# A change to a kernel

A Trainium2 kernel in raw Bass. Each change is traced through the code before it is run; then its result is given, and at the end why.

## The inputs

From the reference program:

~~~python
kernel_name = 'mk_vit_tower_d1_tok_img256_r4_731083'
~~~

The reference program's inputs, by name, type and shape:

~~~text
x: float32 [64, 1, 224, 224]
L0_tok_weight: float32 [1600, 64]
L0_tok_bias: float32 [64]
L0_attn_w_qkv: float32 [192, 64]
L0_attn_b_qkv: float32 [192]
L0_attn_w_proj: float32 [64, 64]
L0_attn_b_proj: float32 [64]
L0_attn_scale: float32 []
L0_attn_riem_scale: float32 []
L0_attn_grassman_scale: float32 []
L0_attn_bn_gamma: float32 [24]
L0_attn_bn_beta: float32 [24]
L0_attn_bn_mean: float32 [24]
L0_attn_bn_var: float32 [24]
L0_attn_conv_w: float32 [8, 24]
L0_attn_conv_b: float32 [8]
L0_ffn_router_w1: float32 [64, 32]
L0_ffn_router_b1: float32 [32]
L0_ffn_router_w2: float32 [32, 6]
L0_ffn_router_b2: float32 [6]
L0_ffn_expert_w1: float32 [6, 64, 64]
L0_ffn_expert_b1: float32 [6, 64]
L0_ffn_expert_w2: float32 [6, 64, 64]
L0_ffn_expert_b2: float32 [6, 64]
L0_ffn_expert_w3: float32 [6, 64, 64]
L0_ffn_expert_b3: float32 [6, 64]
~~~

## The kernel

This version passes the check below. Parts that the changes do not touch are left out, as marked.

~~~python
from contextlib import ExitStack
import concourse.bass as bass
from concourse import mybir
B, IMG = 64, 224
PH, PW, SH, SW = 64, 25, 64, 12
NH = (IMG - PH) // SH + 1
NW = (IMG - PW) // SW + 1
N = NH * NW
C, H = 64, 8
D = C // H
E, RH = 6, 32
EPS = 1e-5
PAIRS = B // 2
COLS = PAIRS * N
GROUPS = 4
GP = PAIRS // GROUPS
GN = GP * N
NC4 = 4
NI = 8
QB = (N + NI - 1) // NI
HI = H * NI
QM = (QB + 1) * NI
XW = SW * (NW - 1) + PW
SP = GP // 2
SN = SP * N
STEPS = 2 * GROUPS
STRIPS = SP * NH
PER = NW + 2
RAWS, ROWS = 3, 2
XG = STRIPS * PER * SW
HS = STRIPS // 2
EN = HS * NW
BG = 2 * XG
DVE_PHASES = (8, 8, 8, 8, 8, 8, 8, 8)
GRAM_BANKS = [7, 6] * 8
SELECT_BANK, COLUMN_BANK, KEY_BANKS = (0, 6), (1, 7), ((0, 1), (6, 7))
WO = (PW + 1) // 2
TOK = WO * C
TT = 2 * N
VW = H * 4 * D
BESIDE = 10
LATE, LATE_AT = 9, 11
T2 = PAIRS // 2
BP = PAIRS // 2
BT = T2 // 2
EW = 2 * E
ROUTE_LOGITS = 3
ROUTE_TOP = ROUTE_LOGITS + 3 + 3 * (E - 1) + 2
ROUTE_ALL = ROUTE_TOP + 5
# ... lines 50 to 59 left out
COL, NCOLS = _columns()
VEC = {n: i for i, n in enumerate(
# ... lines 62 to 64 left out
def vit_tower_kernel(nc, x, wpack, out):
    f32 = mybir.dt.float32
    f32r = mybir.dt.float32r
    ALU = mybir.AluOpType
    ACT = mybir.ActivationFunctionType
    AX = mybir.AxisListType.X
    ds = bass.ds
    with ExitStack() as ctx:
        def sb(name, shape, dtype=f32):
            return ctx.enter_context(nc.sbuf_tensor(name, shape, dtype))
        PS = ctx.enter_context(nc.psum_tensor("banks", [128, 8 * 512], f32))
        bank = [PS[:, 512 * i:512 * (i + 1)] for i in range(8)]
        def bank_pair(i, rows, n):
            return PS[0:rows, 512 * i:512 * (i + 2)].rearrange("p (r c) -> p r c", r=2)[:, :, 0:n]
        W = sb("weights", [128, NCOLS - TOK])
        taps = sb("taps", [128, 2 * TOK])
        def w(name, rows=128):
            a, b = COL[name]
            return W[0:rows, a - TOK:b - TOK]
        def tap(u, r):
            a = (0 if u % 2 == r else TOK) + (u // 2) * C
            return taps[64 * r:64 * r + 64, a:a + C]
        def vec(name, rows=128, n=1):
            a = COL["vec"][0] - TOK + VEC[name]
            return W[0:rows, a:a + n]
# ... lines 90 to 94 left out
        KBD = sb("kbd", [128, PAIRS * 2 * N])
        VBD = sb("vbd", [128, PAIRS * VW])
# ... lines 97 to 118 left out
        wdram = [nc.dram_tensor(f"weight_rows_{g}_dram", (EW, GN), f32, kind="Internal").ap() for g in range(GROUPS)]
# ... lines 120 to 123 left out
        def raw(e):
            return pixels_sb[0][:, (e % RAWS) * XG:(e % RAWS + 1) * XG]
        def phases(g):
            return pixels_sb[1][:, (g % ROWS) * BG:(g % ROWS + 1) * BG].rearrange("p (u s k c) -> p u s k c", u=SW, s=2, k=2)
        at = [0]
        def part(b, n):
            a = at[0]
            at[0] += n
            assert at[0] <= (RAWS * XG, ROWS * BG)[b], at[0]
            return pixels_sb[b][:, a:a + n]
# ... lines 134 to 159 left out
        NR = 2 * E * BT
# ... lines 161 to 163 left out
        S = {n: ctx.enter_context(nc.semaphore(n)) for n in """
# ... lines 165 to 172 left out
            rh_mm rh_done lg_mm lg_done lt_mm route route_exp wt_mm wt_done
            swapped l1 h1_done l2 h2a_done h2b_act h2b_dve wrows_out wsp_in0 wsp_in1 scaled third outt_done out_tr tiles_out stored
            """.split()}
        block = ctx.enter_context(nc.Block())
        outf = out[:, :, :].rearrange("b n c -> (b n) c")
        def gcols(g):
            return slice(g * GN, (g + 1) * GN)
        SHARED = 8
        def output_bank(g):
            return bank[(5, 5, 6, 7)[g]]
        def slot(buf, g):
            return buf[:, (g % 2) * GN:(g % 2 + 1) * GN]
# ... lines 185 to 192 left out
        def norm_parts(buf, g, tag=""):
            a = (GROUPS * (tag == "2") + g) * 8
            return buf[:, a:a + 8]
# ... lines 196 to 244 left out
        def _(pool):
# ... lines 246 to 262 left out
            def inverse_std(g, tag=""):
                pool.wait_ge(S[f"eps{tag}_s"], g + 1)
                pool.tensor_tensor(norm_parts(rstd, g, tag), norm_parts(var_eps, g, tag), minus_half[0:TT, 0:8],
                                   ALU.pow).then_inc(S[f"pow{tag}_s"], 1)
                pool.wait_ge(S[f"pow{tag}_s"], g + 1)
# ... lines 268 to 276 left out
            def keys(b):
                for g in (2 * b, 2 * b + 1):
                    pool.wait_ge(S["k_done"], g + 1)
                    pool.tensor_copy(kbd[:, g * GP:(g + 1) * GP, 0, :],
                                     k_sb[:, gcols(g)].rearrange("p (a n) -> p a n", n=N)).then_inc(S["kbd_k"], 1)
# ... lines 282 to 291 left out
            def second_products():
                pool.wait_ge(S["sel_cp"], 1)
                pool.wait_ge(S["z_mm"], 1)
                J = D // 2
# ... lines 296 to 357 left out
        def steady(step, lo, hi):
            for s in range(lo, hi):
                step(s, s % 2, True)
        @block.scalar
        def _(act):
            def squares_ln(g):
                act.wait_ge(S["cen_mm"], g + 1)
                if g >= 2:
                    act.wait_ge(S["var_mm"], g - 1)
                nc.scalar.activation(slot(sq, g), bank[2][:, 0:GN], ACT.Square).then_inc(S["sq_done"], 1)
            def squares_ln2(g):
                act.wait_ge(S["xc2_done"], g + 1)
                if g >= 2:
                    act.wait_ge(S["var2_mm"], g - 1)
                nc.scalar.activation(slot(sq, g), slot(xc, g), ACT.Square).then_inc(S["sq2_done"], 1)
            def center(g):
                if g >= 2:
                    act.wait_ge(S["xn_done"], g - 1)
                nc.scalar.activation(slot(xc, g), bank[2][:, 0:GN], ACT.Copy).then_inc(S["xc_done"], 1)
            def load_table(i, function):
                nc.scalar.activation(spare[:, i:i + 1], minus_half[:, 0:1], function, scale=-1.0).then_inc(S["table"], 1)
            def pivot_roots(b):
                act.wait_ge(S["pivots"], b + 1)
                nc.scalar.activation(small[:, 32:64], small[:, 0:32], ACT.Sqrt).then_inc(S["qr_pow"], 1)
            def act_copy(dst, src):
                return nc.scalar.activation(dst, src, ACT.Copy)
            def sort(e):
                to_phases(act, act_copy, e, DVE_PHASES[e], SW, "sort_a")
# ... lines 386 to 395 left out
            def queries(g):
                act.wait_ge(S["q_mm"], g + 1)
                nc.scalar.activation(q_sb[:, gcols(g)], bank[4][:, 0:GN], ACT.Identity,
                                     bias=vec("bq")).then_inc(S["q_done"], 1)
            def keys(g):
                act.wait_ge(S["k_mm"], g + 1)
                nc.scalar.activation(k_sb[:, gcols(g)], bank[5][:, 0:GN], ACT.Identity,
                                     bias=vec("bk")).then_inc(S["k_done"], 1)
# ... lines 404 to 411 left out
            def qk_tokens(t):
                act.wait_ge(S["tok_tr"], t + 1)
                if t >= 2:
                    act.wait_ge(S["gram_mm"], t - 1)
                nc.scalar.activation(qk_tok[t % 2], bank[4 + t % 2][0:N, :], ACT.Copy).then_inc(S["qk_tok_done"], 1)
            def grass_keys(b):
                for g in (2 * b, 2 * b + 1):
                    act.wait_ge(S["kp_mm"], g + 1)
                    nc.scalar.activation(kbd[:, g * GP:(g + 1) * GP, 1, :],
                                         bank[KEY_BANKS[b][g % 2]][:, 0:GN].rearrange("p (a n) -> p a n", n=N),
                                         ACT.Copy).then_inc(S["kp_done"], 1)
# ... lines 423 to 464 left out
            keys(3)
            qk_tokens(12)
            qk_tokens(13)
            grass_keys(0)
            qk_tokens(14)
            qk_tokens(15)
            def squares(s, u, wait):
                if wait:
                    act.wait_ge(S["mix"], s - 1)
                act.wait_ge(S["dots"], s + 1)
                src = bank_pair(0, 128, 8 * N)
                e = er[u][:, 0:8 * N].rearrange("p (g c n) -> p g c n", g=2, n=N)
                r = er[u][:, 8 * N:24 * N].rearrange("p (g c) -> p g c", g=2)
                nc.scalar.activation(e, src.rearrange("p g (c k n) -> p g c k n", k=2, n=N)[:, :, :, 0, :],
                                     ACT.Copy).then_inc(S["sq3"], 1)
                nc.scalar.activation(r, src, ACT.Square).then_inc(S["sq3"], 1)
            def exponentials(s, u, wait):
                act.wait_ge(S["sub_s"], s + 1)
                if wait:
                    act.wait_ge(S["tr_s"], s - 1)
                dst = pr[u][:, :].rearrange("p (c g n) -> p (c g) n", g=2, n=64)[:, :, 0:N]
                nc.scalar.activation(dst, tb[u].rearrange("p (a n) -> p a n", n=N),
                                     ACT.Exp).then_inc(S["exp_s"], 1)
            def keys_out(s, u, wait):
                act.wait_ge(S["tr_s"], s + 1)
                if wait:
                    act.wait_ge(S["av_s"], s - 1)
                nc.scalar.activation(pts[u][0:64 + N, :].rearrange("p (h x i) -> p x h i", h=H, i=NI)[:, 0:QB],
                                     bank[4][0:64 + N, 0:QB * HI].rearrange("p (x h i) -> p x h i", x=QB, h=H),
                                     ACT.Copy).then_inc(S["pt_s"], 1)
            def values_out(s):
                act.wait_ge(S["av_s"], s + 1)
                nc.scalar.activation(stash[:, s * 2 * N:(s + 1) * 2 * N].rearrange("p (k n) -> p k n", k=2),
                                     bank[5][:, 0:128].rearrange("p (k n) -> p k n", k=2)[:, :, 0:N], ACT.Copy).then_inc(S["stash_s"], 1)
            def step(s, u, steady=False):
                if steady or 3 <= s < PAIRS + 3:
                    keys_out(s - 3, 1 - u, steady or s >= 5)
                if steady or 2 <= s < PAIRS + 2:
                    exponentials(s - 2, u, steady or s >= 4)
                if steady or s < PAIRS:
                    squares(s, u, steady or s >= 2)
                if 3 <= s < LATE + 3:
                    values_out(s - 3)
            def swap_halves():
                act.wait_ge(S["w_late"], 16)
                b2 = W[:, COL["vec"][0] - TOK + VEC["b2_0"]:COL["vec"][0] - TOK + VEC["b2_0"] + 3]
                for half in range(2):
                    r, other = slice(64 * half, 64 * half + 64), slice(64 * (1 - half), 64 * (1 - half) + 64)
                    nc.scalar.activation(w3s[r, :], w("w3")[other, :], ACT.Copy).then_inc(S["swapped"], 1)
                    nc.scalar.activation(b2s[r, :], b2[other, :], ACT.Copy).then_inc(S["swapped"], 1)
                act.wait_ge(S["swapped"], 4)
            def projection_weights():
                act.wait_ge(S["wproj_mm"], 1)
                nc.scalar.activation(wproj[:, :], bank[6][:, 0:128], ACT.Copy).then_inc(S["wproj_done"], 1)
                nc.scalar.activation(bproj[:, :], bank[6][:, 128:129], ACT.Identity, bias=vec("bproj")).then_inc(S["wproj_done"], 1)
            def router_hidden(b):
                for g in (2 * b, 2 * b + 1):
                    act.wait_ge(S["rh_mm"], g + 1)
                    nc.scalar.activation(slot(rh, g)[0:2 * RH], bank[6 + g % 2][0:2 * RH, 0:GN], ACT.Relu,
                                         bias=vec("br1", 2 * RH)).then_inc(S["rh_done"], 1)
            def router_logits(b):
                for g in (2 * b, 2 * b + 1):
                    act.wait_ge(S["lg_mm"], g + 1)
                    if g >= 2:
                        act.wait_ge(S["lt_mm"], 1)
                    nc.scalar.activation(slot(lg, g)[0:2 * E], bank[6 + g % 2][0:2 * E, 0:GN], ACT.Identity,
                                         bias=vec("br2", 2 * E)).then_inc(S["lg_done"], 1)
            def router_exp(b, k):
                act.wait_ge(S["route"], b * ROUTE_ALL + (ROUTE_LOGITS, ROUTE_TOP)[k])
                nc.scalar.activation(rt[(1, 5)[k]][0:TT, :], rt[(0, 4)[k]][0:TT, :], ACT.Exp).then_inc(S["route_exp"], 1)
            def weights_out(b):
                for g in (2 * b, 2 * b + 1):
                    act.wait_ge(S["wt_mm"], g + 1)
                    if g >= 2:
                        act.wait_ge(S["third"], 3 * (g - 1))
                        act.wait_ge(S["wrows_out"], 32)
                    nc.scalar.activation(slot(wt, g), bank[6 + g % 2][0:EW, 0:GN], ACT.Copy).then_inc(S["wt_done"], 1)
            def hidden_first(m):
                act.wait_ge(S["l1"], m + 1)
                if m >= 2:
                    act.wait_ge(S["l2"], m - 1)
                nc.scalar.activation(h1[m % 2].rearrange("p (i n) -> p i n", i=2), bank_pair(0, 128, GN), ACT.Relu,
                                     bias=vec(f"b1_{m % 3}")).then_inc(S["h1_done"], 1)
            def hidden_second(m):
                g, j = divmod(m, 3)
                act.wait_ge(S["l2"], m + 1)
                if g >= 2:
                    act.wait_ge(S["third"], 3 * (g - 1))
                lo, hi = slice(0, 64), slice(64, 128)
                a, b = h2[2 * (g % 2)], h2[2 * (g % 2) + 1]
                cols = slice(j * GN, (j + 1) * GN)
                nc.scalar.activation(a[lo, cols], bank[2][lo, 0:GN], ACT.Relu, bias=vec(f"b2_{j}")[lo]).then_inc(S["h2a_done"], 1)
                nc.scalar.activation(a[hi, cols], bank[3][hi, 0:GN], ACT.Relu, bias=vec(f"b2_{j}")[hi]).then_inc(S["h2a_done"], 1)
                if m < SHARED:
                    nc.scalar.activation(b[hi, cols], bank[2][hi, 0:GN], ACT.Relu, bias=b2s[hi, j:j + 1]).then_inc(S["h2b_act"], 1)
            def tiles_out(g):
                act.wait_ge(S["out_tr"], g + 1)
                nc.scalar.activation(osb[0:TT, g * 8 * C:(g + 1) * 8 * C], output_bank(g)[0:TT, 0:8 * C],
                                     ACT.Copy).then_inc(S["tiles_out"], 1)
            for s in range(6):
                step(s, s % 2)
                if s == 4:
                    pivot_roots(1)
            steady(step, 6, 8)
            value_tokens(2)
            steady(step, 8, 9)
            value_tokens(3)
            steady(step, 9, 11)
            act.wait_ge(S["sel_mm"], 2)
            nc.scalar.activation(iqk, bank[6][:, 0:256], ACT.Copy).then_inc(S["sel_cp"], 1)
            steady(step, 11, 13)
            act.wait_ge(S["z_mm"], 2)
            nc.scalar.activation(zcols, bank[7][:, 0:D * BP], ACT.Copy).then_inc(S["z_cp"], 1)
            steady(step, 13, 15)
            grass_keys(1)
            steady(step, 15, 18)
            swap_halves()
            projection_weights()
            steady(step, 18, 20)
            for s in range(20, PAIRS + 3):
                step(s, s % 2)
                if s == 21:
                    squares_ln2(0)
                    squares_ln2(1)
                elif s == 26:
                    router_hidden(0)
                elif s == 27:
                    router_logits(0)
                elif s == 28:
                    router_exp(0, 0)
                elif s == 30:
                    router_exp(0, 1)
                elif s == 32:
                    weights_out(0)
            hidden_first(0)
            hidden_second(0)
            hidden_first(1)
            hidden_second(1)
            squares_ln2(2)
            squares_ln2(3)
            hidden_first(2)
            hidden_second(2)
            hidden_first(3)
            hidden_second(3)
            router_hidden(1)
            router_logits(1)
            hidden_first(4)
            hidden_second(4)
            router_exp(1, 0)
            hidden_first(5)
            tiles_out(0)
            hidden_second(5)
            hidden_first(6)
            router_exp(1, 1)
            hidden_second(6)
            hidden_first(7)
            hidden_second(7)
            hidden_first(8)
            weights_out(1)
            tiles_out(1)
            for m in range(8, 12):
                hidden_second(m)
                if m < 11:
                    hidden_first(m + 1)
            tiles_out(2)
            tiles_out(3)
        @block.vector
        def _(dve):
            count = {}
            def link(ins, name):
                count[name] = count.get(name, 0) + 1
                ins.then_inc(S[name], 1)
                dve.wait_ge(S[name], count[name])
            def sort(e):
                to_phases(dve, nc.vector.tensor_copy, e, 0, DVE_PHASES[e], "sort_v")
            def center2(g):
                dve.wait_ge(S["cen2_mm"], g + 1)
                if g >= 2:
                    dve.wait_ge(S["xn2_done"], g - 1)
                nc.vector.tensor_copy(slot(xc, g), bank[6 + g % 2][:, 0:GN]).then_inc(S["xc2_done"], 1)
            def variance_eps(g, var_bank, tag=""):
                dve.wait_ge(S[f"var{tag}_mm"], g + 1)
                nc.vector.tensor_scalar(norm_parts(var_eps, g, tag), bank[var_bank][0:TT, 500:508], EPS, None,
                                        ALU.add).then_inc(S[f"eps{tag}_s"], 1)
            def scale_ln(g):
                dve.wait_ge(S["bc_mm"], g + 1)
                dve.wait_ge(S["xc_done"], g + 1)
                nc.vector.tensor_tensor(n_sb[:, gcols(g)], slot(xc, g), bank[3][:, 0:GN], ALU.mult).then_inc(S["xn_done"], 1)
            def scale_ln2(g):
                dve.wait_ge(S["bc2_mm"], g + 1)
                dve.wait_ge(S["xc2_done"], g + 1)
                nc.vector.tensor_tensor(q_sb[:, gcols(g)], slot(xc, g), bank[6 + g % 2][:, 0:GN], ALU.mult)\
                    .then_inc(S["xn2_done"], 1)
            def keys(g):
                dve.wait_ge(S["k_mm"], g + 1)
                nc.vector.tensor_scalar(k_sb[:, gcols(g)], bank[5][:, 0:GN], vec("bk"), None, ALU.add).then_inc(S["k_done"], 1)
            def gram_blocks(t):
                dve.wait_ge(S["gram_mm"], t + 1)
                if t >= 2:
                    dve.wait_ge(S["cgram_done"], t - 1)
                if t == BT:
                    dve.wait_ge(S["g_mm"], 1)
                gm = gmask[t % 2].rearrange("p (a h d) -> p a h d", a=4, h=H)
                nc.vector.tensor_tensor(gm, bank[GRAM_BANKS[t]][:, 0:4 * C].rearrange("p (a h d) -> p a h d", a=4, d=D),
                                        w("headmask").unsqueeze(1).unsqueeze(3).to_broadcast([128, 4, H, D]),
                                        ALU.mult).then_inc(S["gmask_done"], 1)
                dve.wait_ge(S["gmask_done"], t + 1)
                nc.vector.tensor_reduce(cgram.rearrange("p (d a) -> p a d", d=D)[:, 4 * (t % BT):4 * (t % BT) + 4, :],
                                        gm.rearrange("p a h d -> p a d h"), AX, ALU.add).then_inc(S["cgram_done"], 1)
            A = aug.rearrange("p (h d c) -> p h d c", h=4, d=D)
            rc = small[:, 64:68]
            lrow = small[:, 68:96].rearrange("p (h i) -> p h i", h=4)
            u_ = small[:, 96:128].rearrange("p (h d) -> p h d", h=4)
            npv = small[:, 128:132]
            nrc = small[:, 132:136]
            lc = small[:, 136:164].rearrange("p (h i) -> p h i", h=4)
            sg = small[:, 164:196]
            def qr_load(b):
                if b == 0:
                    dve.wait_ge(S["w_rest"], 16)
                    dve.wait_ge(S["sort_v"], STEPS)
                    dve.wait_ge(S["sort_a"], STEPS)
                nc.vector.tensor_copy(A[:, :, :, 2 * D:3 * D],
                                      w("eye8").rearrange("p (d c) -> p d c", d=D).unsqueeze(1)
                                      .to_broadcast([128, 4, D, D])).then_inc(S["aug_done"], 1)
                dve.wait_ge(S["atop_mm"], b + 1)
                nc.vector.tensor_copy(A[:, :, :, D:2 * D],
                                      bank[2 + 4 * b][:, 0:256].rearrange("p (n h d) -> p h d n", n=D, h=4)).then_inc(S["aug_done"], 1)
                dve.wait_ge(S["g_mm"], b + 1)
                nc.vector.tensor_copy(A[:, :, :, 0:D],
                                      bank[3 + 4 * b][:, 0:256].rearrange("p (n h d) -> p h d n", n=D, h=4)).then_inc(S["aug_done"], 1)
                dve.wait_ge(S["aug_done"], 3 * (b + 1))
            def eliminate(j):
                m = D - 1 - j
                link(nc.vector.reciprocal(rc, A[:, :, j, j]), "elim")
                link(nc.vector.tensor_tensor(lrow[:, :, 0:m], A[:, :, j, j + 1:D],
                                             rc.unsqueeze(2).to_broadcast([128, 4, m]), ALU.mult), "elim")
                tmp = etmp[:, 0:4 * m * 16].rearrange("p (h i c) -> p h i c", h=4, i=m)
# ... lines 703 to 706 left out
            def qr_pivots(b):
                diag = aug.rearrange("p (h r) -> p h r", h=4)[:, :, 0:D * 3 * D:3 * D + 1]
                piv = small[:, 0:32].rearrange("p (h d) -> p h d", h=4)
                nc.vector.tensor_copy(piv, diag).then_inc(S["pivots"], 1)
            def qr_scale(b):
                dve.wait_ge(S["qr_pow"], b + 1)
                link(nc.vector.reciprocal(small[:, 32:64], small[:, 32:64]), "elim")
                rs = small[:, 32:64].rearrange("p (h d) -> p h d", h=4)
                both = A[:, :, :, D:3 * D]
                link(nc.vector.tensor_tensor(both, both, rs.unsqueeze(3).to_broadcast([128, 4, D, 2 * D]), ALU.mult), "elim")
# ... lines 717 to 731 left out
            def signed_inverse(b):
                link(nc.vector.tensor_scalar(sg, small[:, 96:128], 1.0, None, ALU.add), "lu")
                if b == 1:
                    dve.wait_ge(S["sel_mm"], 1)
                nc.vector.tensor_tensor(linv.rearrange("p (h j c) -> p h j c", h=4, j=D), A[:, :, :, 2 * D:3 * D],
                                        sg.rearrange("p (h d) -> p h d", h=4).unsqueeze(3).to_broadcast([128, 4, D, D]),
                                        ALU.mult).then_inc(S["linv_done"], 1)
            def q_times_k(b):
                dve.wait_ge(S["sel_mm"], b + 1)
                J = D // 2
# ... lines 742 to 839 left out
            def normalise(s, u):
                dve.wait_ge(S["av_s"], s + 1)
                nc.vector.reciprocal(rsum[u], bank[5][:, 64:64 + N]).then_inc(S["rsum_s"], 1)
                dve.wait_ge(S["rsum_s"], s - LATE + 1)
                nc.vector.tensor_tensor(n_sb[:, ds(s * N, N)], bank[5][:, 0:N], rsum[u], ALU.mult).then_inc(S["on_s"], 1)
            def normalise_late(s):
                dve.wait_ge(S["stash_s"], s + 1)
                num, den = stash[:, s * 2 * N:(s * 2 + 1) * N], stash[:, (s * 2 + 1) * N:(s + 1) * 2 * N]
                nc.vector.reciprocal(den, den).then_inc(S["late_sum"], 1)
                dve.wait_ge(S["late_sum"], s + 1)
                nc.vector.tensor_tensor(n_sb[:, s * N:(s + 1) * N], num, den, ALU.mult).then_inc(S["late_s"], 1)
            def step(s, u, steady=False, between=None):
                if between is not None:
                    between()
                if steady or 1 <= s < PAIRS + 1:
                    row_max(s - 1, 1 - u, steady or s >= 3)
                if LATE + 3 <= s < PAIRS + 3:
                    normalise(s - 3, 1 - u)
                if LATE_AT <= s < LATE_AT + LATE:
                    normalise_late(s - LATE_AT)
            def hidden_second(m):
                g, j = divmod(m, 3)
                dve.wait_ge(S["l2"], m + 1)
                if g >= 2:
                    dve.wait_ge(S["third"], 3 * (g - 1))
                dve.wait_ge(S["swapped"], 4)
                for r, at in ((slice(0, 64), 3), (slice(64, 128), 2))[0:1 if m < SHARED else 2]:
                    nc.vector.tensor_scalar(h2[2 * (g % 2) + 1][r, j * GN:(j + 1) * GN], bank[at][r, 0:GN],
                                            b2s[r, j:j + 1], 0.0, ALU.add, ALU.max).then_inc(S["h2b_dve"], 1)
            def residual(b):
                for g in (2 * b, 2 * b + 1):
                    dve.wait_ge(S["proj_mm"], g + 1)
                    nc.vector.scalar_tensor_tensor(k_sb[:, gcols(g)], bank[6 + g % 2][:, 0:GN], bproj[:, :],
                                                   h_sb[:, gcols(g)], ALU.add, ALU.add).then_inc(S["h_attn"], 1)
            def v3(a):
                return a[0:TT, :].rearrange("p (t e) -> p t e", e=E)
            def bc(a):
                return a[0:TT, :].unsqueeze(2).to_broadcast([TT, 2 * BT, E])
            def link_r(ins):
                link(ins, "route")
            pv, rank, ge = v3(rt[2]), v3(rt[3]), v3(rt[6])
            def route_logits(b):
                lt = bank[6][0:TT, 0:NR].rearrange("p (t e) -> p t e", e=E)
                dve.wait_ge(S["lt_mm"], b + 1)
                if b == 1:
                    dve.wait_ge(S["wt_mm"], 2)
                link_r(nc.vector.reduce_max(r1[0][0:TT, :], lt, AX))
                link_r(nc.vector.tensor_tensor(v3(rt[0]), lt, bc(r1[0]), ALU.subtract))
                link_r(nc.vector.memset(rt[3][0:TT, :], 0.0))
                assert count["route"] == b * ROUTE_ALL + ROUTE_LOGITS
            def route_rank(b, part):
                if part == 1:
                    return route_top(b)
                dve.wait_ge(S["route_exp"], 2 * b + 1)
                link_r(nc.vector.reduce_sum(r1[1][0:TT, :], v3(rt[1]), AX))
                link_r(nc.vector.reciprocal(r1[1][0:TT, :], r1[1][0:TT, :]))
                link_r(nc.vector.tensor_tensor(v3(rt[2]), v3(rt[1]), bc(r1[1]), ALU.mult))
                rank_shifts(1, 3)
            def rank_shifts(lo, hi):
                for s in range(lo, hi):
                    link_r(nc.vector.tensor_tensor(ge[:, :, s:E], pv[:, :, 0:E - s], pv[:, :, s:E], ALU.is_ge))
                    link_r(nc.vector.tensor_tensor(rank[:, :, s:E], rank[:, :, s:E], ge[:, :, s:E], ALU.add))
                    link_r(nc.vector.scalar_tensor_tensor(rank[:, :, 0:E - s], rank[:, :, 0:E - s], 1.0,
                                                          ge[:, :, s:E], ALU.add, ALU.subtract))
            def route_top(b):
                rank_shifts(3, E)
                link_r(nc.vector.reduce_max(r1[2][0:TT, :], pv, AX))
                link_r(nc.vector.tensor_tensor(v3(rt[4]), pv, bc(r1[2]), ALU.subtract))
                assert count["route"] == b * ROUTE_ALL + ROUTE_TOP
            def route_weights(b):
                link_r(nc.vector.tensor_scalar(rt[3][0:TT, :], rt[3][0:TT, :], 2.0, None, ALU.is_lt))
                dve.wait_ge(S["route_exp"], 2 * b + 2)
                link_r(nc.vector.tensor_tensor(rt[6][0:TT, :], rt[5][0:TT, :], rt[3][0:TT, :], ALU.mult))
                link_r(nc.vector.reduce_sum(r1[3][0:TT, :], v3(rt[6]), AX))
                link_r(nc.vector.reciprocal(r1[0][0:TT, :], r1[3][0:TT, :]))
                link_r(nc.vector.tensor_tensor(v3(rt[0]), v3(rt[6]), bc(r1[0]), ALU.mult))
                assert count["route"] == (b + 1) * ROUTE_ALL
            def scale(m, half):
                g, j = divmod(m, 3)
                dve.wait_ge(S[f"wsp_in{g % 2}"], 64 * (g // 2 + 1))
                if half == 0:
                    dve.wait_ge(S["h2a_done"], 2 * m + 2)
                else:
                    dve.wait_ge(S["h2b_act"], min(m + 1, SHARED))
                    dve.wait_ge(S["h2b_dve"], m + 1 + max(0, m + 1 - SHARED))
                a = h2[2 * (g % 2) + half][:, j * GN:(j + 1) * GN]
                nc.vector.tensor_tensor(a, a, wsp[g % 2][:, (3 * half + j) * GN:(3 * half + j + 1) * GN], ALU.mult)\
                    .then_inc(S["scaled"], 1)
            def add_residual(g):
                dve.wait_ge(S["third"], 3 * (g + 1))
                if g >= 2:
                    dve.wait_ge(S["out_tr"], g - 1)
                nc.vector.tensor_tensor(outt[g % 2], output_bank(g)[:, 0:GN], k_sb[:, gcols(g)], ALU.add).then_inc(S["outt_done"], 1)
            def factorise(i):
                if i < D - 1:
                    eliminate(i)
                elif i == D - 1:
                    qr_pivots(1)
                elif i == D:
                    qr_scale(1)
                elif i <= 2 * D:
                    signs(i - D - 1)
                else:
                    signed_inverse(1)
            at_step = {0: ((), (0,)), 1: ((), (1,)), 2: ((2,), (3,)), 3: ((4,), (5,)), 4: ((6, 7), ()), 5: ((), (8, 9)),
                       6: ((10,), (11,)), 7: ((12,), (13,)), 8: ((14,), (15,)), 9: ((16,), (17,))}
            for s in range(0, 14):
                mid, after = at_step.get(s, ((), ()))
                step(s, s % 2, s >= 6, lambda: [factorise(i) for i in mid])
                if s == 0:
                    qr_load(1)
                for i in after:
                    factorise(i)
            steady(step, 14, 20)
            mid = {29: lambda: route_rank(0, 0), 30: lambda: route_rank(0, 1), 32: lambda: route_weights(0)}
            for s in range(20, PAIRS + 3):
                step(s, s % 2, False, mid.get(s))
                if s == 20:
                    residual(0)
                elif s == 21:
                    center2(0)
                    center2(1)
                elif s == 22:
                    variance_eps(0, 6, "2")
                    variance_eps(1, 7, "2")
                elif s == 24:
                    scale_ln2(0)
                    scale_ln2(1)
                elif s == 28:
                    route_logits(0)
            hidden_second(0)
            residual(1)
            scale(0, 0)
            hidden_second(1)
            center2(2)
            center2(3)
            scale(0, 1)
            variance_eps(2, 6, "2")
            variance_eps(3, 7, "2")
            scale(1, 0)
            hidden_second(2)
            scale(1, 1)
            scale_ln2(2)
            scale_ln2(3)
            hidden_second(3)
            scale(2, 0)
            scale(2, 1)
            scale(3, 0)
            hidden_second(4)
            route_logits(1)
            scale(3, 1)
            add_residual(0)
            route_rank(1, 0)
            hidden_second(5)
            scale(4, 0)
            scale(4, 1)
            route_rank(1, 1)
            hidden_second(6)
            scale(5, 0)
            scale(5, 1)
            route_weights(1)
            hidden_second(7)
            add_residual(1)
            for m in range(8, 12):
                hidden_second(m)
                scale(m - 2, 0)
                scale(m - 2, 1)
            scale(10, 0)
            scale(10, 1)
            add_residual(2)
            scale(11, 0)
            scale(11, 1)
            add_residual(3)
        @block.tensor
        def _(pe):
            def embed(g, u0, u1):
                if u0 == 0:
                    pe.wait_ge(S["sort_v"], 2 * g + 2)
                    if g >= 1:
                        pe.wait_ge(S["gelu_done"], 4 * g)
                    else:
                        pe.wait_ge(S["taps_done"], 2)
                for u in range(u0, u1):
                    if u == DVE_PHASES[2 * g]:
                        pe.wait_ge(S["sort_a"], 2 * g + 2)
                    j = u // SW
                    for r in range(2):
                        rr = slice(64 * r, 64 * r + 64)
                        for s in range(2):
                            src = phases(g)[rr, u % SW, s].rearrange("p k (a j) -> p (k a) j", j=PER)[:, :, j:j + NW]
                            last = nc.tensor.matmul(bank[r][64 * s:64 * s + 64, 0:2 * EN], tap(u, r), src,
                                                    start=(u == 0), stop=(u == PW - 1))
                if u1 == PW:
                    last.then_inc(S["embed"], 1)
            def center(g, center_bank, src, tag=""):
                nc.tensor.matmul(bank[center_bank][:, 0:GN], w("center"), src[:, gcols(g)],
                                 start=True, stop=True).then_inc(S[f"cen{tag}_mm"], 1)
            def variance(g, var_bank, tag=""):
                for t in range(4):
                    last = nc.tensor.matmul(bank[var_bank][0:TT, 500 + 2 * t:502 + 2 * t], slot(sq, g)[:, t * TT:(t + 1) * TT],
                                            w("avg")[:, 0:128:64], start=True, stop=True)
                last.then_inc(S[f"var{tag}_mm"], 1)
            def broadcast(g, bc_bank, tag=""):
                pe.wait_ge(S[f"pow{tag}_s"], g + 1)
                for t in range(4):
                    for half in range(2):
                        r = norm_parts(rstd, g, tag)[:, 2 * t + half:2 * t + half + 1].to_broadcast([TT, C])
                        last = nc.tensor.matmul(bank[bc_bank][64 * half:64 * half + 64, t * TT:(t + 1) * TT], r,
                                                ident[0:TT, 0:TT], start=True, stop=True)
                last.then_inc(S[f"bc{tag}_mm"], 1)
            def center1(g):
                pe.wait_ge(S["gelu_done"], 4 * (g + 1))
                if g >= 1:
                    pe.wait_ge(S["xc_done"], g)
                    pe.wait_ge(S["sq_done"], g)
                if g == 2:
                    pe.wait_ge(S["aug_done"], 2)
                center(g, 2, h_sb)
            def variance1(g):
                pe.wait_ge(S["sq_done"], g + 1)
                if g >= 1:
                    pe.wait_ge(S["xn_done"], g)
                if g == 2:
                    pe.wait_ge(S["aug_done"], 3)
                variance(g, 3)
            def broadcast1(g):
                broadcast(g, 3)
            def q_and_k(g):
                pe.wait_ge(S["xn_done"], g + 1)
                if g >= 1:
                    pe.wait_ge(S["qk_tok_done"], 4 * g)
                nc.tensor.matmul(bank[4][:, 0:GN], w("wq"), n_sb[:, gcols(g)], start=True, stop=True).then_inc(S["q_mm"], 1)
                nc.tensor.matmul(bank[5][:, 0:GN], w("wk"), n_sb[:, gcols(g)], start=True, stop=True).then_inc(S["k_mm"], 1)
            def tokens(t):
                pe.wait_ge(S["q_done"], t // 4 + 1)
                pe.wait_ge(S["k_done"], t // 4 + 1)
                if t >= 2:
                    pe.wait_ge(S["qk_tok_done"], t - 1)
                for a in range(2):
                    c = slice((2 * t + a) * N, (2 * t + a + 1) * N)
                    for k, src in enumerate((q_sb, k_sb)):
                        last = nc.tensor.transpose(bank[4 + t % 2][0:N, (2 * a + k) * 128:(2 * a + k + 1) * 128], src[:, c], ident)
                last.then_inc(S["tok_tr"], 1)
            def values_of(g):
# ... lines 1084 to 1111 left out
            def to_rows(dst, src):
                for n in range(D):
                    for r0 in range(0, 128, 32):
                        last = nc.tensor.matmul(dst[r0:r0 + 32, n * 32:(n + 1) * 32], src[:, n * 32:(n + 1) * 32],
                                                ident[:, r0:r0 + 32], start=True, stop=True)
                return last
# ... lines 1118 to 1125 left out
            def gram_rows(b):
                pe.wait_ge(S["cgram_done"], (b + 1) * BT)
                pe.wait_ge(S["xn_done"], 2 * (b + 1))
                to_rows(bank[3 + 4 * b], cgram).then_inc(S["g_mm"], 1)
# ... lines 1130 to 1141 left out
            def m_to_columns(b):
                pe.wait_ge(S["mstep"], (D // 2 + 2) * (b + 1))
                for c in range(D):
                    for i in range(4):
                        last = nc.tensor.matmul(bank[COLUMN_BANK[b]][32 * i:32 * i + 32, c * BP:(c + 1) * BP], mmat[:, c * 32:(c + 1) * 32],
                                                w("eye64")[:, BP * i:BP * (i + 1)], start=True, stop=True)
                last.then_inc(S["z_mm"], 1)
# ... lines 1149 to 1164 left out
            def at(f, *args):
                return lambda: f(*args)
            def cvec():
                pe.wait_ge(S["prep"], 11)
                for k in range(3):
                    last = nc.tensor.matmul(bank[7][0:HI, 508:509], w("conv", HI)[:, k * HI:(k + 1) * HI], mixc[0:HI, k:k + 1],
                                            start=(k == 0), stop=(k == 2))
                last.then_inc(S["cvec_mm"], 1)
# ... lines 1173 to 1244 left out
            def block_at(c, r):
                x = 4 * r + 2 * (c % 2) + (c // 2 if r == 0 else 1 - c // 2)
                return min(x, QB - 1)
# ... lines 1248 to 1298 left out
            def projection_weights():
                pe.wait_ge(S["perm_done"], 1)
                nc.tensor.matmul(bank[6][:, 0:128], perm[:, :], w("wproj"), start=True, stop=True)
                nc.tensor.matmul(bank[6][:, 128:129], w("wproj"), vec("bv"), start=True, stop=True).then_inc(S["wproj_mm"], 1)
# ... lines 1303 to 1320 left out
            def center2(b):
                pe.wait_ge(S["h_attn"], 2 * b + 2)
                for g in (2 * b, 2 * b + 1):
                    center(g, 6 + g % 2, k_sb, "2")
            def variance2(b):
                for g in (2 * b, 2 * b + 1):
                    pe.wait_ge(S["xc2_done"], g + 1)
                    pe.wait_ge(S["sq2_done"], g + 1)
                    variance(g, 6 + g % 2, "2")
            def broadcast2(b):
                for g in (2 * b, 2 * b + 1):
                    broadcast(g, 6 + g % 2, "2")
            def router_hidden(b):
                for g in (2 * b, 2 * b + 1):
                    pe.wait_ge(S["xn2_done"], g + 1)
                    nc.tensor.matmul(bank[6 + g % 2][0:2 * RH, 0:GN], w("wr1"), q_sb[:, gcols(g)],
                                     start=True, stop=True).then_inc(S["rh_mm"], 1)
            def router_logits(b):
                for g in (2 * b, 2 * b + 1):
                    pe.wait_ge(S["rh_done"], g + 1)
                    nc.tensor.matmul(bank[6 + g % 2][0:2 * E, 0:GN], w("wr2", 2 * RH), slot(rh, g)[0:2 * RH],
                                     start=True, stop=True).then_inc(S["lg_mm"], 1)
            def router_transposes(b):
                pe.wait_ge(S["lg_done"], 2 * b + 2)
                for t in range(BT):
                    last = nc.tensor.transpose(bank[6][0:TT, t * 2 * E:(t + 1) * 2 * E], lg[0:2 * E, t * TT:(t + 1) * TT],
                                               ident[0:2 * E, 0:2 * E])
                last.then_inc(S["lt_mm"], 1)
            def route_weights(b):
                pe.wait_ge(S["route"], (b + 1) * ROUTE_ALL)
                for g in (2 * b, 2 * b + 1):
                    for t in range(4):
                        tt = 4 * (g % 2) + t
                        last = nc.tensor.transpose(bank[6 + g % 2][0:EW, t * TT:(t + 1) * TT],
                                                   rt[0][0:TT, tt * EW:(tt + 1) * EW], ident[0:TT, 0:TT])
                    last.then_inc(S["wt_mm"], 1)
            def layer1(m):
                g, j = divmod(m, 3)
                pe.wait_ge(S["xn2_done"], g + 1)
                pe.wait_ge(S["h1_done"], m)
                for c in range(2):
                    for r in range(2):
                        rows = slice(64 * r, 64 * r + 64)
                        last = nc.tensor.matmul(bank[r][64 * c:64 * c + 64, 0:GN],
                                                w("w1")[rows, j * 128 + 64 * c:j * 128 + 64 * c + 64],
                                                q_sb[rows, gcols(g)], start=True, stop=True)
                last.then_inc(S["l1"], 1)
            def layer2(m):
                j = m % 3
                pe.wait_ge(S["h1_done"], m + 1)
                pe.wait_ge(S["h2a_done"], 2 * m)
                pe.wait_ge(S["h2b_act"], min(m, SHARED))
                pe.wait_ge(S["h2b_dve"], m + max(0, m - SHARED))
                for i in range(2):
                    for k in range(2):
                        rows = slice(64 * k, 64 * k + 64)
                        to = i if k == 0 else 1 - i
                        last = nc.tensor.matmul(bank[2 + k][64 * to:64 * to + 64, 0:GN],
                                                w("w2")[rows, j * 128 + 64 * k:j * 128 + 64 * k + 64],
                                                h1[m % 2][rows, i * GN:(i + 1) * GN], start=True, stop=True)
                last.then_inc(S["l2"], 1)
            def third_layer(m):
                g, j = divmod(m, 3)
                if j == 0:
                    if g == 0:
                        pe.wait_ge(S["on_s"], PAIRS - LATE)
                    elif g == 1:
                        pe.wait_ge(S["tiles_out"], 1)
                    pe.wait_ge(S["wt_done"], g + 1)
                    nc.tensor.matmul(output_bank(g)[:, 0:GN], w("b3", EW), slot(wt, g), start=True, stop=False)
                pe.wait_ge(S["scaled"], 2 * m + 2)
                pe.wait_ge(S["swapped"], 4)
                for half in range(2):
                    wk = w("w3") if half == 0 else w3s
                    last = nc.tensor.matmul(output_bank(g)[64 * half:64 * half + 64, 0:GN], wk[:, j * C:(j + 1) * C],
                                            h2[(2 * g + half) % 4][:, j * GN:(j + 1) * GN], start=False, stop=(j == 2))
                last.then_inc(S["third"], 1)
            def output_tiles(g):
                pe.wait_ge(S["outt_done"], g + 1)
                for t in range(4):
                    last = nc.tensor.transpose(output_bank(g)[0:TT, t * 2 * C:(t + 1) * 2 * C], outt[g % 2][:, t * TT:(t + 1) * TT], ident)
                last.then_inc(S["out_tr"], 1)
            step(0, 0)
            for s in range(1, 6):
                step(s, s % 2)
            steady(step, 6, 8)
            values_of(2)
            steady(step, 8, 9)
            values_of(3)
            steady(step, 9, 11)
            select_q_and_k(1)
            step(11, 1, True)
            step(12, 0, True)
            m_to_columns(1)
            step(13, 1, True)
            step(14, 0, True)
            grass_keys(1)
            step(15, 1, True)
            pe.wait_ge(S["kp_done"], 4)
            steady(step, 16, 18)
            projection_weights()
            steady(step, 18, 20)
            after = {20: project, 21: center2, 22: variance2, 24: broadcast2, 26: router_hidden, 27: router_logits, 28: router_transposes,
                     32: route_weights}
            for s in range(20, PAIRS + 3):
                step(s, s % 2)
                if s in after:
                    after[s](0)
                elif s == PAIRS + 1:
                    layer1(0)
                elif s == PAIRS + 2:
                    layer2(0)
            layer1(1)
            project(1)
            layer2(1)
            center2(1)
            layer1(2)
            variance2(1)
            layer2(2)
            layer1(3)
            broadcast2(1)
            third_layer(0)
            third_layer(1)
            layer2(3)
            router_hidden(1)
            layer1(4)
            router_logits(1)
            third_layer(2)
            layer2(4)
            router_transposes(1)
            layer1(5)
            output_tiles(0)
            layer2(5)
            layer1(6)
            third_layer(3)
            third_layer(4)
            layer2(6)
            layer1(7)
            third_layer(5)
            layer2(7)
            layer1(8)
            route_weights(1)
            output_tiles(1)
            for m in range(8, 12):
                layer2(m)
                if m < 11:
                    layer1(m + 1)
                if m >= 9:
                    third_layer(m - 3)
            third_layer(9)
            output_tiles(2)
            third_layer(10)
            third_layer(11)
            output_tiles(3)
def _pack(np, f):
    P = np.zeros((128, NCOLS), np.float32)
    def at(name):
        a, b = COL[name]
        return P[:, a:b]
    tok = f["L0_tok_weight"].reshape(PH, PW, C)
    ta = at("tok").reshape(128, WO, C)
    for w in range(PW):
        v, par = divmod(w, 2)
        ta[64 * par:64 * par + 64, v] = tok[:, w]
    at("tok")[:] = ta.reshape(128, -1)
    V = at("vec")
    def rep(a, times):
        return np.concatenate([a] * times)
    bqkv = f["L0_attn_b_qkv"]
    V[:, VEC["tok_bias"]] = rep(f["L0_tok_bias"], 2)
    for i, n in enumerate(("bq", "bk", "bv")):
        V[:, VEC[n]] = rep(bqkv[i * C:(i + 1) * C], 2)
    V[:, VEC["bproj"]] = rep(f["L0_attn_b_proj"], 2)
    V[0:2 * RH, VEC["br1"]] = rep(f["L0_ffn_router_b1"], 2)
    V[0:2 * E, VEC["br2"]] = rep(f["L0_ffn_router_b2"], 2)
    for j in range(3):
        V[:, VEC[f"b1_{j}"]] = f["L0_ffn_expert_b1"][2 * j:2 * j + 2].reshape(-1)
        V[:, VEC[f"b2_{j}"]] = f["L0_ffn_expert_b2"][2 * j:2 * j + 2].reshape(-1)
    for k in range(3):
        for src, n in (("gamma", "gamma"), ("beta", "beta"), ("mean", "mean"), ("var", "var")):
            V[0:HI, VEC[f"{n}_{k}"]] = np.repeat(f[f"L0_attn_bn_{src}"][k * H:(k + 1) * H], NI)
        V[:, VEC[f"scale_{k}"]] = f[("L0_attn_scale", "L0_attn_riem_scale", "L0_attn_grassman_scale")[k]]
    V[0:HI, VEC["conv_b"]] = np.repeat(f["L0_attn_conv_b"], NI)
    V[:, VEC["eps"]] = EPS
    at("ident")[:] = np.eye(128)
    at("eye64")[0:64] = np.eye(64)
    at("eye64")[64:128] = np.eye(64)
    for half in range(2):
        s = slice(64 * half, 64 * half + 64)
        at("center")[s, s] = np.eye(64) - 1.0 / 64
        at("avg")[s, s] = 1.0 / 64
        for h in range(H):
            at("headmask")[64 * half + D * h:64 * half + D * h + D, h] = 1.0
        at("wq")[s, s] = f["L0_attn_w_qkv"][0:C].T
        at("wk")[s, s] = f["L0_attn_w_qkv"][C:2 * C].T
        at(("wv_a", "wv_b")[half])[s, :] = f["L0_attn_w_qkv"][2 * C:].T
        at("wproj")[s, s] = f["L0_attn_w_proj"].T
        at("wr1")[s, RH * half:RH * half + RH] = f["L0_ffn_router_w1"]
        at("wr2")[RH * half:RH * half + RH, E * half:E * half + E] = f["L0_ffn_router_w2"]
        for part in range(2):
            r = EW * part + E * half
            at("b3")[r:r + E, s] = f["L0_ffn_expert_b3"]
            at("erow")[r:r + E, E * half:E * half + E] = np.eye(E)
        for e in range(E):
            c0 = (e // 2) * 128 + 64 * (e % 2)
            at("w1")[s, c0:c0 + 64] = f["L0_ffn_expert_w1"][e]
    for e in range(E):
        r = 64 * (e % 2)
        c0 = (e // 2) * 128 + r
        at("w2")[r:r + 64, c0:c0 + 64] = f["L0_ffn_expert_w2"][e]
        at("w3")[r:r + 64, (e // 2) * C:(e // 2 + 1) * C] = f["L0_ffn_expert_w3"][e]
    at("eye8")[:] = np.eye(D).reshape(-1)
    for k in range(3):
        for i in range(NI):
            rows = at("conv")[i:HI:NI]
            rows[:, k * HI + i:(k + 1) * HI:NI] = f["L0_attn_conv_w"][:, k * H:(k + 1) * H].T
    return P
def kernel(**inputs):
    import numpy as _np
    import concourse.bacc as _bacc
    from concourse.bass_utils import run_bass_kernel_spmd as _run
    f = {k: _np.asarray(v) for k, v in inputs.items()}
    arrays = {"in_x_dram": _np.ascontiguousarray(f["x"]), "in_w_dram": _pack(_np, f)}
    nc = _bacc.Bacc("TRN2", target_bir_lowering=False, num_devices=1)
    f32 = mybir.dt.float32
    x = nc.dram_tensor("in_x_dram", (B, 1, IMG, IMG), f32, kind="ExternalInput").ap()
    wp = nc.dram_tensor("in_w_dram", (128, NCOLS), f32, kind="ExternalInput").ap()
    out = nc.dram_tensor("out_0_dram", (B, N, C), f32, kind="ExternalOutput").ap()
# ... lines 1549 to 1552 left out
~~~

## The check

Each version is built for the chip and then run in the instruction-level simulator with its race detector on. The run must end, and the outputs must be finite and agree with the reference within bounds. A version can fail by a data race, a semaphore race, a deadlock, NaN or inf, wrong values, a read of memory that it has not written, or a refusal by the build. The simulator fills memory that was never written with NaN and refuses most reads of bytes that still belong to an earlier tile.

## Change 1, to the kernel above

~~~diff
--- before.py
+++ after.py
@@ -536,7 +536,7 @@
                 for g in (2 * b, 2 * b + 1):
                     act.wait_ge(S["wt_mm"], g + 1)
                     if g >= 2:
-                        act.wait_ge(S["third"], 3 * (g - 1))
+                        act.wait_ge(S["third"], 3 * (g - 2) + 1)
                         act.wait_ge(S["wrows_out"], 32)
                     nc.scalar.activation(slot(wt, g), bank[6 + g % 2][0:EW, 0:GN], ACT.Copy).then_inc(S["wt_done"], 1)
             def hidden_first(m):
@@ -605,12 +605,12 @@
             hidden_first(2)
             hidden_second(2)
             hidden_first(3)
+            router_hidden(1)
             hidden_second(3)
-            router_hidden(1)
             router_logits(1)
             hidden_first(4)
+            router_exp(1, 0)
             hidden_second(4)
-            router_exp(1, 0)
             hidden_first(5)
             tiles_out(0)
             hidden_second(5)
@@ -619,13 +619,16 @@
             hidden_second(6)
             hidden_first(7)
             hidden_second(7)
+            weights_out(1)
             hidden_first(8)
-            weights_out(1)
+            hidden_second(8)
+            hidden_first(9)
             tiles_out(1)
-            for m in range(8, 12):
-                hidden_second(m)
-                if m < 11:
-                    hidden_first(m + 1)
+            hidden_second(9)
+            hidden_first(10)
+            hidden_second(10)
+            hidden_first(11)
+            hidden_second(11)
             tiles_out(2)
             tiles_out(3)
         @block.vector
@@ -969,44 +972,52 @@
                     route_logits(0)
             hidden_second(0)
             residual(1)
-            scale(0, 0)
             hidden_second(1)
             center2(2)
             center2(3)
+            scale(0, 0)
             scale(0, 1)
             variance_eps(2, 6, "2")
             variance_eps(3, 7, "2")
+            hidden_second(2)
             scale(1, 0)
-            hidden_second(2)
             scale(1, 1)
             scale_ln2(2)
             scale_ln2(3)
-            hidden_second(3)
             scale(2, 0)
             scale(2, 1)
-            scale(3, 0)
+            hidden_second(3)
+            route_logits(1)
+            add_residual(0)
             hidden_second(4)
-            route_logits(1)
-            scale(3, 1)
-            add_residual(0)
             route_rank(1, 0)
             hidden_second(5)
+            route_rank(1, 1)
+            hidden_second(6)
+            scale(3, 0)
+            scale(3, 1)
+            route_weights(1)
+            hidden_second(7)
             scale(4, 0)
             scale(4, 1)
-            route_rank(1, 1)
-            hidden_second(6)
             scale(5, 0)
             scale(5, 1)
-            route_weights(1)
-            hidden_second(7)
+            hidden_second(8)
             add_residual(1)
-            for m in range(8, 12):
-                hidden_second(m)
-                scale(m - 2, 0)
-                scale(m - 2, 1)
+            hidden_second(9)
+            scale(6, 0)
+            scale(6, 1)
+            hidden_second(10)
+            scale(7, 0)
+            scale(7, 1)
+            scale(8, 0)
+            scale(8, 1)
+            hidden_second(11)
+            scale(9, 0)
+            scale(9, 1)
+            add_residual(2)
             scale(10, 0)
             scale(10, 1)
-            add_residual(2)
             scale(11, 0)
             scale(11, 1)
             add_residual(3)
@@ -1435,38 +1446,42 @@
             layer2(1)
             center2(1)
             layer1(2)
+            layer2(2)
             variance2(1)
-            layer2(2)
             layer1(3)
             broadcast2(1)
             third_layer(0)
+            router_hidden(1)
+            layer2(3)
             third_layer(1)
-            layer2(3)
-            router_hidden(1)
+            router_logits(1)
             layer1(4)
-            router_logits(1)
             third_layer(2)
+            router_transposes(1)
             layer2(4)
-            router_transposes(1)
             layer1(5)
             output_tiles(0)
             layer2(5)
             layer1(6)
-            third_layer(3)
-            third_layer(4)
             layer2(6)
             layer1(7)
+            layer2(7)
+            third_layer(3)
+            route_weights(1)
+            layer1(8)
+            third_layer(4)
+            layer2(8)
+            layer1(9)
             third_layer(5)
-            layer2(7)
-            layer1(8)
-            route_weights(1)
             output_tiles(1)
-            for m in range(8, 12):
-                layer2(m)
-                if m < 11:
-                    layer1(m + 1)
-                if m >= 9:
-                    third_layer(m - 3)
+            layer2(9)
+            layer1(10)
+            layer2(10)
+            third_layer(6)
+            layer1(11)
+            third_layer(7)
+            layer2(11)
+            third_layer(8)
             third_layer(9)
             output_tiles(2)
             third_layer(10)
~~~

### Trace

1. The diff, in order.
 - ACT `weights_out`: the wait on `third` for g>=2 goes from `3 * (g - 1)` to `3 * (g - 2) + 1`. This guards buffer `wt`, slots 0/1.
 - ACT tail: `router_hidden(1)` moves before `hidden_second(3)`, `router_exp(1, 0)` before `hidden_second(4)`, and `weights_out(1)` before `hidden_first(8)`. The m=8..11 loop is unrolled, with `tiles_out(1)` after `hidden_first(9)`.
 - DVE tail: `scale`, `hidden_second`, `route_*` and `add_residual` are reordered. These touch h2, rt, outt and banks 2, 3, 5, 6, 7.
 - PE tail: `layer2(2)` moves before `variance2(1)`; the router, `third_layer` and `route_weights` calls are interleaved differently. These touch banks 0-3, 5, 6, 7.

2. Relaxed wait: can `wt` be overwritten while still read? `slot(wt, g)` for g=2 is slot 0. Its printed readers are the `w("b3", EW), slot(wt, g)` matmul in `third_layer(0)` and the row DMA.
 - For g=2 the wait is now third>=1. That count comes from the last matmul of `third_layer(0)`, issued after the b3 matmul. The Trainium skill's TensorE page says matmuls start and complete in program order, so the b3 read is over.
 - For g=3 the wait is third>=4, posted by `third_layer(3)`, the call that reads slot 1.
 - The DMA readers stay under `wrows_out` >= 32. Direct readers are closed.

3. Did the old count also protect something else? Old third>=6 at g=3 implied scaled>=12, so `wsp[1]` was free of group 1 before `wt_done` reached 4. New third>=4 implies only scaled>=8, so `scale(4)` and `scale(5)` may still read `wsp[1]` when the g=3 weights become available. Whether the refill of `wsp[1]` waits on `scaled` itself stands in the left-out lines (196 to 244), and cannot be decided here. No printed line shows it relying on `wt_done` alone. This stays as the residual risk.

4. PE up to `third_layer(0)`: can the earlier `layer2(2)` block? It needs h1_done>=3, h2a_done>=4, h2b_act>=2 and h2b_dve>=2.
 - ACT reaches `hidden_first(2)` after `squares_ln2(2)` and `(3)`, which need xc2_done 3 and 4.
 - DVE `center2(2)`, `(3)` follow `hidden_second(1)` and need cen2_mm, issued on PE before `layer1(2)`.
 - `variance2(1)` follows; DVE `variance_eps(2)` then feeds the pool's pow, and `broadcast2(1)` finds pow2_s>=3.
 - DVE `scale(0, *)` precedes this and needs only m=0 results plus the group-0 load. No cycle.

5. Router section. PE `router_hidden(1)` needs xn2_done 3 and 4. DVE gets there after `hidden_second(2)` (l2>=3, already issued) and `scale(1, *)`.
 - ACT `router_hidden(1)` comes before its `hidden_second(3)`. PE issues the matching matmul before `layer2(3)`, so neither holds the other. `layer2(3)` needs h1_done>=4 from `hidden_first(3)`, which precedes it on ACT.
 - `third_layer(1)` needs scaled>=4, given by `scale(1)`.
 - PE `router_logits(1)` waits rh_done; ACT then copies logits; `third_layer(2)` needs scaled>=6 from `scale(2)`, ahead of DVE `route_logits(1)`.
 - `router_transposes(1)` waits lg_done>=4, and DVE waits lt_mm>=2.
 - ACT `router_exp(1, 0)` before `hidden_second(4)`: it waits for `route`, which DVE supplies without l2=5. `layer2(4)` needs h1_done>=5, already posted by `hidden_first(4)`. Clear.

6. Middle trips. `layer2(5)` needs h2b_dve>=5 from DVE `hidden_second(4)`. `layer2(6)` needs 6 from `hidden_second(5)`, after `route_rank(1, 0)`, whose route_exp>=3 is posted.
 - `hidden_second(6)` on both engines needs l2>=7 and third>=3; both exist, so h2 slots 0/1 are no longer read.
 - `layer2(7)` needs h1_done>=8 and h2a_done>=14; ACT passes `router_exp(1, 1)` first, fed by DVE `route_rank(1, 1)`.
 - `third_layer(3)` needs tiles_out>=1, wt_done>=2 and scaled>=8. DVE `scale(3, *)` stands straight after `hidden_second(6)`.
 - DVE `route_weights(1)` needs route_exp>=4, posted before ACT `hidden_second(6)`. PE `route_weights(1)` then proceeds.

7. `weights_out(1)` before `hidden_first(8)`: does PE wait for h1_done=9 first? PE order is `third_layer(3)`, `route_weights(1)`, `layer1(8)` (h1_done>=8), `third_layer(4)` (scaled>=10), then `layer2(8)` (h1_done>=9). wt_mm 3 and 4 and third 4 all precede it, so ACT goes through. `scale(4)` and `scale(5)` follow DVE `hidden_second(7)`, which needs only l2=8. Closed.

8. Last trips. `layer2(9)` needs h2b_dve>=9+1=10; m=0..7 give 8 and m=8 gives 2, so 10 after `hidden_second(8)`.
 - `third_layer(5)` needs scaled>=12, all before DVE `hidden_second(8)`. `hidden_second(9)` needs third>=6, issued before `layer2(9)`.
 - `output_tiles(1)` needs outt_done>=2; `add_residual(1)` needs third>=6. ACT `tiles_out(1)` needs out_tr>=2, before `layer2(9)`, and `hidden_first(9)` ahead of it needs l1>=10.
 - `layer2(10)`: 12 from `hidden_second(9)`. `third_layer(6)`: 14 from `scale(6)`. `third_layer(7)`: 16 from `scale(7)` after `hidden_second(10)`. `layer2(11)`: h2b_dve 14, posted.
 - `third_layer(8)`: 18, before `hidden_second(11)`. `third_layer(9)`: 20, then `add_residual(2)` with third>=9. Scales run in m order 0..11, so the counts name the right tiles.

9. PSUM banks. Bank 5 is rewritten by `third_layer(3)` after tiles_out>=1, and by `output_tiles` after outt_done. Banks 6/7: `router_hidden` follows xn2_done, `router_logits` follows rh_done, transposes follow lg_done>=4, and `route_weights` follows the full `route` count. `third_layer(6)` on bank 6 waits wt_done>=3, which is ACT's read of bank 6; bank 7 waits 4. Could a `start=True` in between clear an open sum? The Trainium skill's PSUM page limits the clearing to the written bank and quadrants; between `third_layer(3)` and `(5)` only banks 0-3, 6 and 7 are written, and between 6 and 8 only 0-3. The sums survive.

10. h2 and rt. `scale(m)` waits for h2a, h2b_act and h2b_dve of its m. `route_logits(1)` overwrites rt[0] after wt_mm>=2. `outt[0]` is rewritten after out_tr>=1. These hold under the new orders.

11. Weighing: no printed cycle or unordered access was found. The riskiest new access is the earlier write of `wt` slot 1, closed by third>=4 with PE's in-order completion. The unseen `wsp` refill is the one open point, and would be a data race if it leaned on the old wait. The forecast is a pass.

Verdict before the run: it passes the check (chance of passing: 81 in 100).

### Result

The version passed the check. It also gave the right result on a Trainium2 chip.

## Why change 1 passed

A near version deadlocked:

~~~text
DeadlockException: Deadlock detected!
simulate(): machine quiescent with 5 timeline(s) still parked — deadlock:
  Core 0: ACT waits for PE, PE waits for ACT.
  Core 0: ACT is stuck at I-934 (EventSemaphore, just before kernel.py:541): third (Sem213) is 5 and must be >= 6. PE I-5352 (Matmult, kernel.py:1406) would add 1, but comes 13 instructions after I-5337, where PE is stuck; 6 more instructions would add to it.
  Core 0: PE is stuck at I-5337 (EventSemaphore, just before kernel.py:1389): h1_done (Sem204) is 8 and must be >= 9. ACT I-938 (Activation, kernel.py:546) would add 1, but comes 3 instructions after I-934, where ACT is stuck; 3 more instructions would add to it.
[cut]
~~~

From that version to this one:

~~~diff
--- before.py
+++ after.py
@@ -537,5 +537,5 @@
                     act.wait_ge(S["wt_mm"], g + 1)
                     if g >= 2:
-                        act.wait_ge(S["third"], 3 * (g - 1))
+                        act.wait_ge(S["third"], 3 * (g - 2) + 1)
                         act.wait_ge(S["wrows_out"], 32)
                     nc.scalar.activation(slot(wt, g), bank[6 + g % 2][0:EW, 0:GN], ACT.Copy).then_inc(S["wt_done"], 1)
@@ -615,6 +615,6 @@
             tiles_out(0)
             hidden_second(5)
+            hidden_first(6)
             router_exp(1, 1)
-            hidden_first(6)
             hidden_second(6)
             hidden_first(7)
~~~

The easiest place to break was ACT's `weights_out(1)`, now before `hidden_first(8)`, while PE runs `third_layer(5)` only after `layer2(8)`. For g=3, `act.wait_ge(S["third"], 3 * (g - 2) + 1)` asks for 4. PE posts 4 in `third_layer(3)`, and 5 in `third_layer(4)`, both before `layer2(8)`. ACT therefore passes, runs `hidden_first(8)` and raises `h1_done` to the 9 that `layer2(8)` needs.

The near version kept `3 * (g - 1)`, which is 6. Its message shows exactly that cycle: ACT at I-934 with `third` at 5 of 6, PE at I-5337 with `h1_done` at 8 of 9, and each missing increment behind the other's stop. The second hunk, `hidden_first(6)` around `router_exp(1, 1)`, does not enter this cycle.

The lower count still protects `wt`: in `third_layer(3)` the b3 matmul on `slot(wt, 3)`'s slot, filled by g=1, is issued before the matmul that posts 4. By the Trainium skill's TensorE page, matmuls complete in program order. The row DMA is covered by `wrows_out` >= 32, as far as printed. The cycle comes from the code and the message; the in-order rule comes from the skill page.

The trace in hindsight. Step 7 decided it, by walking PE from `third_layer(3)` to `layer2(8)` against ACT's new order; step 2 supplied the safety of the lower count.

One side claim in step 7 is false: `hidden_second(7)` "needs only l2=8". For m=7, g is 2, so DVE also waits for `third` >= 3 and `swapped` >= 4; both are already posted, so the conclusion stands.

Step 3 rested on left-out lines for the `wsp` refill. Its counts hold (`scaled` 12 against 8), and the pass shows the race detector reported nothing there in this run; the guarding line remains unseen. Step 2's row DMA reader is also left out. The chip result was right in its own run.

To carry over. When a consumer's copy moves earlier on one queue, check that the count it waits for is posted before the other queue's next wait on that queue, and that a lowered count still follows the last read of the buffer.
